# A change to a kernel

A Trainium2 kernel in raw Bass. Each change is traced through the code before it is run; then its result is given, and at the end why.

## The inputs

From the reference program:

~~~python
kernel_name = 'mk_recurrent_d1_jaxref_r4_70e197'
~~~

The reference program's inputs, by name, type and shape:

~~~text
L0_attn_input: float32 [8, 1024, 256]
L0_attn_Wq: float32 [256, 256]
L0_attn_Wk: float32 [256, 256]
L0_attn_Wv: float32 [256, 256]
L0_attn_Wo: float32 [256, 256]
L0_attn_bo: float32 [256]
L0_ffn_g1: float32 [256]
L0_ffn_w_qkv: float32 [256, 768]
L0_ffn_w_o: float32 [256, 256]
L0_ffn_g2: float32 [256]
L0_ffn_w_router: float32 [256, 8]
L0_ffn_w1: float32 [8, 256, 512]
L0_ffn_w2: float32 [8, 512, 256]
~~~

## The kernel

This version passes the check below. Parts that the changes do not touch are left out, as marked.

~~~python
from contextlib import ExitStack
import concourse.bass as bass
from concourse import mybir
FP32, BF16 = mybir.dt.float32, mybir.dt.bfloat16
I32, U32 = mybir.dt.int32, mybir.dt.uint32
ALU = mybir.AluOpType
ACT = mybir.ActivationFunctionType
AX = mybir.AxisListType
B, T, E = 8, 1024, 256
TOK = B * T
P = 128
HEADS, HD = 16, 16
GROUPS, GH = 4, 4
# ... lines 14 to 16 left out
TT = T // P
TILES = TOK // P
UNITS = 2 * B * GROUPS
UB = B * GROUPS
VW = 32
YW = HD + 1
PARTS = 3
Q_PART = (0, 0, 1, 1, 0, 2)
K_PART = (0, 1, 0, 1, 2, 0)
BANDS = len(Q_PART)
SROWS = BANDS * HD
# ... lines 28 to 30 left out
BIG = 3e38
def apart(engine, sem, value, passed):
    engine.wait_ge(sem, value)
    engine.sem_inc(passed, 1)
def looped(engine, count, body):
    body(0)
    with engine.Fori(1, count) as i:
        body(i)
# ... lines 39 to 42 left out
    def turn(b):
        for half in range(2):
            def chunk(d, half=half):
                bb, hh = b + (half + d) // 2, (half + d) % 2
                return (bb, hh, 2 * bb + hh) if not isinstance(b, int) or 0 <= bb < B else None
            for q in range(4):
                step(chunk, q)
# ... lines 50 to 57 left out
class Chain:
    def __init__(self, engine, sem, base):
        self.engine, self.sem, self.base, self.n = engine, sem, base, 0
    def __call__(self, instruction):
        self.n += 1
        instruction.then_inc(self.sem, 1)
        self.engine.wait_ge(self.sem, self.base + self.n)
NORM_STEPS = 4
def project(nc, x, w_main_t, w_qkv, g1, rope_main, rope_head, identity, xn_d, qk_d, v_d):
    with ExitStack() as ctx:
        sb = lambda name, shape, dt=FP32: ctx.enter_context(nc.sbuf_tensor("a_" + name, shape, dt))
        sem = lambda name: ctx.enter_context(nc.semaphore("a_" + name))
# ... lines 70 to 73 left out
        ident = sb("ident", [P, P])
# ... lines 75 to 82 left out
        junk = sb("junk", [P, CT, E])
# ... lines 84 to 123 left out
        with nc.Block() as block:
            @block.sync
            def _(sp):
# ... lines 127 to 140 left out
                def step(chunk, q):
# ... lines 142 to 146 left out
                    if q == 0 and chunk(-1):
                        b, half, c = chunk(-1)
                        sp.wait_ge(v_read, CT * (c + 1))
                        for a in range(2):
                            for g in range(GROUPS):
                                unit = b * GROUPS + (a * UB + g)
# ... lines 153 to 156 left out
                    at, p = ago(chunk, q, 1)
                    if at:
                        store_parts(at[0], at[1], p, 1, main_lo, main_parts, main_out)
                    at, p = ago(chunk, q, 5)
# ... lines 161 to 169 left out
            def _(pool):
                def load(b, half):
                    pool.dma_start(xin[half][:, :, :],
                                   x[chunk_rows(b, half), :].rearrange("(t p) e -> p t e", p=P)
                                   ).then_inc(x_in[half], 16)
# ... lines 175 to 185 left out
                def step(chunk, q):
# ... lines 187 to 192 left out
                    at, p = ago(chunk, q, 1)
                    if at:
                        low(at[2], p, main_mid, main_rest, main_parts, main_lo)
                    at, p = ago(chunk, q, 5)
# ... lines 197 to 213 left out
            def _(dve):
# ... lines 215 to 261 left out
                def rotate(half, c, t):
# ... lines 263 to 277 left out
                    nc.vector.tensor_tensor(qkr[half][:, t, :], ra[:, t % 2, :], rb[:, t % 2, :],
                                            ALU.add).then_inc(rotated, 1)
                def rest_of(c, q, bank, hi, lo, rest, parts, read):
# ... lines 281 to 283 left out
                    nc.vector.tensor_tensor(rest[q % 2][:, :], ps[:, bank, :], parts[q % 2][:, 0, :],
                                            ALU.subtract).then_inc(read, 1)
                def step(chunk, q):
                    if chunk(0):
                        rotate(chunk(0)[1], chunk(0)[2], q)
                    if chunk(2):
                        norms(*chunk(2), q)
                    if chunk(0):
                        rest_of(chunk(0)[2], q, 6, main_hi, main_lo, main_rest, main_parts, main_read)
                    if chunk(-1):
                        rest_of(chunk(-1)[2], q, 7, turned_hi, turned_lo, turned_rest, turned_parts, turned_read)
                run(dve, step)
            @block.scalar
            def _(act):
                act.wait_ge(vconst, 4)
                def high(c, q, bank, done, out, parts, hi):
                    act.wait_ge(done, CT * c + q + 1)
                    at_least(act, out[q % 2], 32 * (2 * c + q // 2))
                    nc.scalar.copy(parts[q % 2][:, 0, :], ps[:, bank, :]).then_inc(hi, 1)
                def middle(c, q, read, rest, parts, mid):
                    act.wait_ge(read, CT * c + q + 1)
                    nc.scalar.copy(parts[q % 2][:, 1, :], rest[q % 2][:, :]).then_inc(mid, 1)
                def step(chunk, q):
# ... lines 307 to 313 left out
                    if chunk(1):
                        _, half, c = chunk(1)
                        bank = 2 * (q % 2)
# ... lines 317 to 320 left out
                    at, p = ago(chunk, q, 1)
                    if at:
                        middle(at[2], p, main_read, main_rest, main_parts, main_mid)
                    at, p = ago(chunk, q, 5)
                    if at:
                        middle(at[2], p, turned_read, turned_rest, turned_parts, turned_mid)
                    if chunk(0):
# ... lines 328 to 331 left out
                        nc.scalar.copy(vst[half][:, :, q, :, 0:HD],
                                       ps[:, 5, :].rearrange("p (a h d) -> p a h d", a=2, d=HD)).then_inc(v_read, 1)
# ... lines 334 to 338 left out
            def _(pe):
                pe.wait_ge(w_in, 16 * 6)
                pe.wait_ge(w_ready, KC + 2)
                def step(chunk, q):
                    if chunk(1):
# ... lines 344 to 348 left out
                        for s, src in enumerate((xn[half], rx[half], xr[half])):
                            for k in range(KC):
                                col = (s * KC + k) * P
# ... lines 352 to 354 left out
                    if chunk(0):
                        _, half, c = chunk(0)
                        s = CT * c + q
                        tok = slice(q * P, (q + 1) * P)
# ... lines 359 to 366 left out
                        for a, (src, w) in enumerate(((2, w2), (0, w1))):
# ... lines 368 to 376 left out
                    if chunk(-1):
                        _, half, c = chunk(-1)
                        if q == 0:
                            pe.wait_ge(rotated, CT * (c + 1))
                        at_least(pe, turned_read, CT * c + q)
                        for t in range(CT):
                            last = nc.tensor.transpose(ps[:, 7, t * P:(t + 1) * P], qkr[half][:, t, q * P:(q + 1) * P],
                                                       ident[:, :])
                        last.then_inc(turned_done, 1)
# ... lines 386 to 427 stand in the diff
        pb = lambda name, shape: ctx.enter_context(nc.psum_tensor("b_" + name, shape, FP32))
        sem = lambda name: ctx.enter_context(nc.semaphore("b_" + name))
# ... lines 430 to 679 stand in the diff
        sem = lambda name: ctx.enter_context(nc.semaphore(f"{tag}_{name}"))
        self.nc, self.ps, self.attention, self.w_out, self.ident, self.y_d = nc, ps, attention, w_out, ident, y_d
        self.yt = [sb(f"yt{n}", [P, GROUPS, CH]) for n in range(2)]
        self.yn = [sb(f"yn{n}", [P, E]) for n in range(2)]
        self.ynt = [sb(f"ynt{n}", [P, KC, P]) for n in range(2)]
        self.rden = [sb(f"rden{n}", [P, HEADS]) for n in range(2)]
        self.y_in = [sem(f"y_in{n}") for n in range(2)]
        self.cleared = sem("cleared")
        self.flipped, self.rden_ready, self.yn_ready = sem("flipped"), sem("rden_ready"), sem("yn_ready")
# ... lines 689 to 692 left out
    def load(self, queue, b, half):
        unit = b * GROUPS + self.attention * UB
        for h in range(GH):
            queue.dma_start(self.yt[half][VW * h:VW * h + YW, :, :],
                            self.y_d[bass.ds(unit, GROUPS), h, :, half * CH:(half + 1) * CH]
                            .rearrange("g r t -> r g t")).then_inc(self.y_in[half], 16)
    def tensor(self, pe, chunk, q):
        nc, ps = self.nc, self.ps
        if chunk(0):
            b, half, c = chunk(0)
            s = CT * c + q
            if q == 0:
                pe.wait_ge(self.y_in[half], 16 * GH * (b + 1))
            at_least(pe, self.yn_ready, s - 1)
            for g in range(GROUPS):
                last = nc.tensor.transpose(ps[:, q % 2, g * P:(g + 1) * P],
                                           self.yt[half][:, g, q * P:(q + 1) * P], self.ident[:, :])
            last.then_inc(self.flipped, 1)
        at, t = ago(chunk, q, 1)
# ... lines 712 to 719 left out
        at, t = ago(chunk, q, 2)
# ... lines 721 to 728 left out
    def vector(self, dve, chunk, q):
# ... lines 730 to 734 left out
        nc.vector.reciprocal(self.rden[q % 2][:, :], y[:, :, HD]).then_inc(self.rden_ready, 1)
        dve.wait_ge(self.rden_ready, s + 1)
        at_least(dve, self.back, s - 1)
        nc.vector.tensor_tensor(self.yn[q % 2][:, :].rearrange("p (h d) -> p h d", d=HD), y[:, :, 0:HD],
                                self.rden[q % 2][:, :].rearrange("p (h o) -> p h o", o=1)
                                .broadcast_to((P, HEADS, HD)), ALU.mult).then_inc(self.yn_ready, 1)
    def scalar(self, act, chunk, q):
        at, t = ago(chunk, q, 1)
# ... lines 743 to 751 left out
def block_mid(nc, w_o, w_router, g2, identity, xn_d, y_d, z_d, h_d, logits):
    with ExitStack() as ctx:
        sb = lambda name, shape, dt=FP32: ctx.enter_context(nc.sbuf_tensor("c_" + name, shape, dt))
        sem = lambda name: ctx.enter_context(nc.semaphore("c_" + name))
# ... lines 756 to 759 left out
        ident = sb("ident", [P, P])
# ... lines 761 to 764 left out
        junk = sb("junk", [P, CT, E])
# ... lines 766 to 770 left out
        ps = ctx.enter_context(nc.psum_tensor("c_ps", [P, 8, 512], FP32))
# ... lines 772 to 775 left out
        heads = HeadsOut(nc, ctx, "c_out", ps, 0, wo, ident, y_d)
        def rows(b, half):
            return bass.ds(b * T + half * CH, CH)
        with nc.Block() as block:
            @block.sync
            def _(sp):
                for dst, src in ((wo[:, :, :], w_o.rearrange("(k p) n -> p k n", p=P)),
                                 (wr[:, :, :], w_router.rearrange("(k p) n -> p k n", p=P)),
                                 (g2c[:, :], g2), (ident[:, :], identity)):
                    sp.dma_start(dst, src).then_inc(w_in, 16)
# ... lines 786 to 819 left out
                def step(chunk, q):
                    if q == 2 and chunk(-1):
                        pool.wait_ge(ms_ready, chunk(-1)[2] + 1)
                        nc.gpsimd.tensor_tensor(out=rrms[:, :], in0=ms[:, :], in1=neghalf[:, :],
                                                op=ALU.pow).then_inc(rsq, 1)
# ... lines 825 to 850 left out
            def _(act):
                act.wait_ge(w_in, 16 * 4)
                def step(chunk, q):
                    heads.scalar(act, chunk, q)
                    if q == 1 and chunk(-2):
                        c = chunk(-2)[2]
                        act.wait_ge(h_flipped, c + 1)
                        for k in range(KC):
                            nc.scalar.activation(ht[:, k, :], ps[:, 6 + k, :], ACT.Copy,
                                                 scale=g2c[:, k:k + 1]).then_inc(ht_ready, 1)
                over_out_quarters(act, step)
            @block.vector
            def _(dve):
                heads.clear()
                def step(chunk, q):
                    heads.vector(dve, chunk, q)
                    at, t = ago(chunk, q, 2)
# ... lines 868 to 904 left out
def route(nc, ones_in, upper_in, iota_in, token_parts, slot_rows, h_d, logits, occupied, gather_row, scatter_row):
# ... lines 906 to 909 left out
    with ExitStack() as ctx:
        sb = lambda name, shape, dt=FP32: ctx.enter_context(nc.sbuf_tensor("d_" + name, shape, dt))
        sem = lambda name: ctx.enter_context(nc.semaphore("d_" + name))
# ... lines 913 to 919 left out
        probs = sb("probs", [P, EXPERTS, TILES])
# ... lines 921 to 929 left out
        top = sb("top", [P, TILES])
# ... lines 931 to 937 left out
        part = sb("part", [P, EXPERTS])
        need = sb("need", [P, EXPERTS])
        slot = sb("slot", [P, EXPERTS, TILES])
# ... lines 941 to 948 left out
        const_in, steps, exp_ready, gates_out = sem("const_in"), sem("steps"), sem("exp_ready"), sem("gates_out")
# ... lines 950 to 993 left out
                def turn(i):
                    for n in range(OH):
                        pe.wait_ge(oh_ready, OH * i + n + 1)
                        for e in range(EXPERTS):
                            w = SLOTB * VALS
                            last = nc.tensor.matmul(
                                ps[:, 3, e * w:(e + 1) * w], onehot[n][:, e, :],
                                rhs[:, bass.ds(OH * i + n, 1), e, :, :].rearrange("p t a v -> p (t a v)"),
                                start=False, stop=False, skip_group_check=True)
                        last.then_inc(oh_used, 1)
# ... lines 1004 to 1095 left out
                def turn(i):
                    for n in range(OH):
                        at_least(dve, oh_used, OH * (i - 1) + n + 1)
                        v.tensor_tensor(onehot[n][:, :, :],
                                        iota[:, :].rearrange("p (o s) -> p o s", o=1).broadcast_to((P, EXPERTS, P)),
                                        slot_t[:, bass.ds(OH * i + n, 1), :].rearrange("p t e -> p (t e)")
                                        .rearrange("p (e o) -> p e o", o=1).broadcast_to((P, EXPERTS, P)),
                                        ALU.is_equal).then_inc(oh_ready, 1)
# ... lines 1104 to 1122 left out
        sb = lambda name, shape, dt=FP32: ctx.enter_context(nc.sbuf_tensor("e_" + name, shape, dt))
        sem = lambda name: ctx.enter_context(nc.semaphore("e_" + name))
        pair = lambda name: [sem(f"{name}{n}") for n in range(2)]
        ident = sb("ident", [P, P])
# ... lines 1127 to 1135 left out
        const_in, w_in, xe_in, added = sem("const_in"), pair("w_in"), pair("xe_in"), sem("added")
# ... lines 1137 to 1143 left out
                def turn(i):
                    for n in range(2):
                        at_least(sp, down, SLOTB * (2 * i + n - 1))
                        sp.dma_start(w1[n][:, :, :], w1_in[2 * i + n, :, :].rearrange("(k p) f -> p k f", p=P)
                                     ).then_inc(w_in[n], 16)
                        sp.dma_start(w2[n][:, :, :], w2_in[2 * i + n, :, :].rearrange("(k p) f -> p k f", p=P)
                                     ).then_inc(w_in[n], 16)
# ... lines 1151 to 1251 left out
        sb = lambda name, shape, dt=FP32: ctx.enter_context(nc.sbuf_tensor("f_" + name, shape, dt))
        sem = lambda name: ctx.enter_context(nc.semaphore("f_" + name))
# ... lines 1254 to 1256 left out
        ident = sb("ident", [P, P])
# ... lines 1258 to 1265 left out
        heads = HeadsOut(nc, ctx, "f_out", ps, 1, wo, ident, y_d)
        def rows(b, half):
            return bass.ds(b * T + half * CH, CH)
# ... lines 1269 to 1274 left out
                def load(dst, src, arrived, b, half):
                    sp.dma_start(dst[half][:, :, :], src[rows(b, half), :].rearrange("(t p) e -> p t e", p=P)
                                 ).then_inc(arrived[half], 16)
# ... lines 1278 to 1301 left out
                def step(chunk, q):
                    at, t = ago(chunk, q, 3)
                    if at:
                        b, half, c = at
                        if t == 0:
                            pool.wait_ge(x_in[half], 16 * b + 16)
                            at_least(pool, out_out[half], 16 * b)
                        pool.wait_ge(gated, CT * c + t + 1)
                        nc.gpsimd.tensor_tensor(out=res[half][:, t, :], in0=s_sb[half][:, t, :],
                                                in1=xin[half][:, t, :], op=ALU.add).then_inc(res_ready, 1)
# ... lines 1312 to 1318 left out
                def step(chunk, q):
                    heads.scalar(act, chunk, q)
                    if q == 1 and chunk(0):
                        b, half, c = chunk(0)
                        act.wait_ge(z_in[half], 16 * b + 16)
                        at_least(act, gated, CT * (c - 1))
                        nc.scalar.activation(g[half][:, :, :], z[half][:, :, :], ACT.Silu).then_inc(g_ready, 1)
# ... lines 1326 to 1353 left out
    y_d = scratch("y_scratch", (UNITS, GH, YW, T))
# ... lines 1355 to 1374 left out
    row, col = np.arange(P)[:, None], np.arange(P)[None, :]
    eye = (row == col).astype(np.float32)
    mask = np.zeros((P, 512), np.float32)
# ... lines 1378 to 1422 left out
~~~

## The check

Each version is built for the chip and then run in the instruction-level simulator with its race detector on. The run must end, and the outputs must be finite and agree with the reference within bounds. A version can fail by a data race, a semaphore race, a deadlock, NaN or inf, wrong values, a read of memory that it has not written, or a refusal by the build. The simulator fills memory that was never written with NaN and refuses most reads of bytes that still belong to an earlier tile. The race detector takes semaphore waits and drains, with what follows from them, as order. Queue order serves between TensorE's matmuls and transposes, except in the row-tile case below; on another engine it does not order a compute instruction's write after an earlier compute instruction's read, whatever the distance. It also counts as data races, when nothing orders them, two engines on one PSUM bank and 32-partition quadrant, reads included; two matmuls from different row tiles of one tiling mode into one bank and quadrant; and two Pool instructions in which different Q7 cores both read or both write the same 16 partitions, the cores being counted from each operand's start partition. A wait on an engine's compute instruction covers its earlier compute instructions. Most reads of SBUF or PSUM bytes last written under another tensor's name are refused, padding included.

## Change 1, to the kernel above

~~~diff
--- before.py
+++ after.py
@@ -386,42 +386,55 @@
                 run(pe, step)
 RING = 4
 PBUFS = 4
-BANKS = 3
-MAX_TILES = [(7, 0), (0, 0), (7, 1), (1, 0), (6, 0), (2, 0), (6, 1), (3, 0), (5, 0), (5, 1), (4, 0), (4, 1)]
-MAXIMA = [(h, t, p) for h in range(GH) for t, p in MAX_TILES]
-LAST_MAX = [max(k for k, it in enumerate(MAXIMA) if it[0] == h) for h in range(GH)]
-ROWS = [0, 1]
-RD = GH // len(ROWS)
-SCORES = ([(j, half, (h,)) for j in range(4) for h in range(GH) for half in range(2)]
-          + [(j, 1, (h,)) for j in (4, 5) for h in range(GH)]
-          + [(6, 1, (0, 1)), (6, 1, (2, 3)), (7, 1, (0, 1, 2, 3))])
-LAST_SCORES = [max(g for g, it in enumerate(SCORES) if it[0] == j) for j in range(TT)]
-VALUES = [(j, half) for j in range(TT) for half in range(j // 4, 2)]
-RPU = len(SCORES) + len(ROWS)
-MPU = len(MAXIMA)
-FIRST_ROW_LAG = 5
-MAX_AHEAD = 21
-VALUES_LAG = 3
-PERIOD = ("MMSSMSMVSMSMSMMSVSMSMRVMSSMMSMVMSSMSMMSSMSMSMSMVMSSSMMSMSVMS"
-          "MSSMMVMSMSMSVMSSMSMMVMRSMVSMSMSMVMMSMSMSSMSMV")
-def unit_steps():
-    steps, n, g, row, k, m = [], 0, 0, 0, MAX_AHEAD, -VALUES_LAG
-    for kind in PERIOD:
-        if kind == "S":
-            steps.append(("scores", n, g))
-            n, g = n + 1, g + 1
-        elif kind == "R":
-            steps.append(("row", n, row))
-            n, row = n + 1, row + 1
-        elif kind == "M":
-            steps.append(("max", 1 + k // MPU, k % MPU))
-            k += 1
-        else:
-            steps.append(("values", m // len(VALUES), m % len(VALUES)))
-            m += 1
-    return steps
-STEPS = unit_steps()
-ROW_PLACES = [step[1] for step in STEPS if step[0] == "row"]
+MASK_TERM = SROWS + PARTS
+PIECES = [
+    [(0, 0, 0, 512)],
+    [(3, 0, 0, 128), (1, 0, 128, 384)],
+    [(0, 1, 0, 512)],
+    [(2, 0, 0, 256), (6, 1, 256, 256)],
+    [(1, 1, 0, 512)],
+    [(2, 1, 0, 512)],
+    [(3, 1, 0, 512)],
+    [(4, 1, 0, 512)],
+    [(7, 1, 0, 128), (5, 1, 128, 384)],
+]
+STEPS = len(PIECES)
+DIAGONAL = [s for s in range(STEPS) if any(j // 4 == half for j, half, _, _ in PIECES[s])]
+ROW_STEP, ROW_AFTER = 6, 1
+SPU = GH * STEPS + 1
+PV_LAG = 2
+GPP = 2 * 4 + 1
+GPU = GH // 2 * GPP
+SLOTS = 2
+AHEAD = 10
+def score_index(s, h):
+    return GH * s + h + (1 if (s, h) > (ROW_STEP, ROW_AFTER) else 0)
+ROW_INDEX = score_index(ROW_STEP, ROW_AFTER) + 1
+def score_uses(unit, n):
+    return 1 + SPU * unit + n
+def unit_at(i, r, d=0):
+    return i + (r + d) // RING, (r + d) % RING
+def exists(i, r):
+    return not isinstance(i, int) or 0 <= RING * i + r < UNITS
+def over_steps(engine, step):
+    for r in range(RING):
+        for s in range(STEPS):
+            step(0, r, s)
+    with engine.Fori(1, UNITS // RING - 1) as i:
+        for r in range(RING):
+            for s in range(STEPS):
+                step(i, r, s)
+    for r in range(RING):
+        for s in range(STEPS):
+            step(UNITS // RING - 1, r, s)
+    for s in range(PV_LAG):
+        step(UNITS // RING, 0, s)
+def before(i, r, s, lag):
+    d = (s - lag) // STEPS
+    return (*unit_at(i, r, d), (s - lag) % STEPS)
+def group_of(i, r, slot):
+    g = AHEAD + slot
+    return (*unit_at(i, r, 1 + g // GPU), g % GPU)
 def attend(nc, identity, causal_mask, qk_d, v_d, y_d):
     with ExitStack() as ctx:
         sb = lambda name, shape, dt=FP32: ctx.enter_context(nc.sbuf_tensor("b_" + name, shape, dt))
@@ -430,250 +443,271 @@
         qs = [sb(f"qs{r}", [P, GH, T], BF16) for r in range(RING)]
         ks = [sb(f"ks{r}", [P, GH, T], BF16) for r in range(RING)]
         vv = [sb(f"vv{r}", [P, TT, GH * VW]) for r in range(RING)]
-        yo = [sb(f"yo{r}", [P, T]) for r in range(2)]
-        probs = [sb(f"probs{r}", [P, GH, T]) for r in range(PBUFS)]
+        yo = [sb(f"yo{r}", [P, 2, 512]) for r in range(2)]
+        probs = [sb(f"probs{r}", [P, GH, 512]) for r in range(PBUFS)]
         ident_f = sb("ident_f", [P, P])
-        ident = sb("ident", [P, P], BF16)
-        mask = sb("mask", [P, 512])
-        junk = sb("junk", [P, BANKS, 512])
-        pmax = sb("pmax", [P, GH, TT, 2])
-        negm = sb("negm", [P, GH, TT])
-        nrest = sb("nrest", [P, GH, TT])
-        mparts = [sb(f"mparts{m}", [P, PARTS, RD, TT], BF16) for m in ROWS]
-        mrows = [sb(f"mrows{m}", [PARTS * RD * TT, P], BF16) for m in ROWS]
+        neg_ident = sb("neg_ident", [P, P], BF16)
+        mask_f = sb("mask_f", [P, 512])
+        mask = sb("mask", [P, 2, P], BF16)
+        block_max = [sb(f"block_max{n}", [P, GH, 5, 8]) for n in range(2)]
+        top = sb("top", [P, GH, TT])
+        rest = sb("rest", [P, GH, TT])
+        mparts = sb("mparts", [P, PARTS, GH, TT], BF16)
+        mrows = sb("mrows", [PARTS * GH * TT, P], BF16)
         acc = pb("acc", [P, 2, 512])
-        st = pb("st", [P, BANKS, 512])
-        sm = pb("sm", [P, BANKS, 512])
-        const_in, ident_ready, pmax_ready, ones_ready = (sem("const_in"), sem("ident_ready"), sem("pmax_ready"),
-                                                         sem("ones_ready"))
+        st = pb("st", [P, 2, 512])
+        sm = pb("sm", [P, 4, 512])
+        const_in, const_ready, ones_ready = sem("const_in"), sem("const_ready"), sem("ones_ready")
         qk_in, v_in = [sem(f"qk_in{r}") for r in range(RING)], [sem(f"v_in{r}") for r in range(RING)]
         y_out = [sem(f"y_out{n}") for n in range(2)]
         st_ready, st_read = sem("st_ready"), sem("st_read")
         sm_ready, sm_read = sem("sm_ready"), sem("sm_read")
         mask_done, pv_done = sem("mask_done"), sem("pv_done")
-        negm_ready, split_chain, mparts_ready = sem("negm_ready"), sem("split_chain"), sem("mparts_ready")
+        top_ready, split_chain, mparts_ready = sem("top_ready"), sem("split_chain"), sem("mparts_ready")
         y_ready, rows_in = sem("y_ready"), sem("rows_in")
-        dve_passed, pool_passed = sem("dve_passed"), sem("pool_passed")
-        def st_uses(unit, n):
-            return len(ROWS) + RPU * unit + n
-        def st_bank(n):
-            return (len(ROWS) + n) % BANKS
-        def over_units(engine, do_step):
-            def shifted(i, r, d, step):
-                do_step(i + (r + d) // RING, (r + d) % RING, step)
-            def period(i, r):
-                n = 0
-                for kind, a, b in STEPS:
-                    if kind == "scores" or kind == "row":
-                        if kind == "scores" or not isinstance(i, int) or RING * i + r + 1 < UNITS:
-                            do_step(i, r, (kind, n, b))
-                            n += 1
-                    elif not isinstance(i, int) or 0 <= RING * i + r + a < UNITS:
-                        shifted(i, r, a, (kind, b))
-            stream = [(0, k) for k in range(MPU)] + [(1, k) for k in range(MAX_AHEAD)]
-            for n, (r, k) in enumerate(stream):
-                do_step(0, r, ("max", k))
-                if n - FIRST_ROW_LAG in LAST_MAX:
-                    h = LAST_MAX.index(n - FIRST_ROW_LAG)
-                    if h % RD == RD - 1:
-                        do_step(0, -1, ("row", RPU - len(ROWS) + h // RD, h // RD))
-            for r in range(RING):
-                period(0, r)
-            with engine.Fori(1, UNITS // RING - 1) as i:
-                for r in range(RING):
-                    period(i, r)
-            for r in range(RING):
-                period(UNITS // RING - 1, r)
-            for m in range(len(VALUES) - VALUES_LAG, len(VALUES)):
-                do_step(UNITS // RING - 1, RING - 1, ("values", m))
+        pool_passed = sem("pool_passed")
         with nc.Block() as block:
             @block.sync
             def _(sp):
                 sp.dma_start(ident_f[:, :], identity).then_inc(const_in, 16)
-                sp.dma_start(mask[:, :], causal_mask).then_inc(const_in, 16)
+                sp.dma_start(mask_f[:, :], causal_mask).then_inc(const_in, 16)
                 def load(i, r):
                     unit = RING * i + r
                     for band in range(BANDS):
-                        rows = slice(band * HD, (band + 1) * HD)
+                        at = slice(band * HD, (band + 1) * HD)
                         for which, part, dst in ((0, Q_PART[band], qs[r]), (1, K_PART[band], ks[r])):
-                            sp.dma_start(dst[rows, :, :],
+                            sp.dma_start(dst[at, :, :],
                                          qk_d[unit, which, part, :, :].rearrange("(h f) t -> f h t", f=HD)
                                          ).then_inc(qk_in[r], 16)
                     sp.dma_start(vv[r][:, :, :], v_d[unit, :, :].rearrange("(t p) n -> p t n", p=P)
                                  ).then_inc(v_in[r], 16)
                 def store(i, r):
-                    sp.wait_ge(y_ready, RING * i + r + 1)
+                    sp.wait_ge(y_ready, 2 * (RING * i + r + 1))
                     for h in range(GH):
-                        sp.dma_start(y_d[RING * i + r, h, :, :], yo[r % 2][VW * h:VW * h + YW, :]
-                                     ).then_inc(y_out[r % 2], 16)
+                        sp.dma_start(y_d[RING * i + r, h, :, :], yo[r % 2][VW * h:VW * h + YW, :, :]
+                                     .rearrange("p b c -> p (b c)")).then_inc(y_out[r % 2], 16)
                 def rows(i, r):
-                    i, r = i + r // RING, r % RING
-                    unit = RING * i + r
-                    if isinstance(unit, int) and unit >= UNITS:
-                        return
-                    for m in ROWS:
-                        first = isinstance(unit, int) and unit == 0
-                        sp.wait_ge(st_read, m + 1 if first else st_uses(unit - 1, ROW_PLACES[m] + 1))
-                        for p in range(PARTS):
-                            sp.dma_start(qs[r][SROWS + p:SROWS + p + 1, RD * m:RD * (m + 1), :]
-                                         .rearrange("o h (t q) -> o (h t) q", q=P),
-                                         mrows[m][p * RD * TT:(p + 1) * RD * TT, :]).then_inc(rows_in, 16)
-                def turn(i):
-                    for r in range(RING):
-                        sp.wait_ge(pv_done, TT * (RING * i + r + 1))
-                        load(i + 1, r)
-                        store(i, r)
-                        rows(i, r + 2)
+                    for p in range(PARTS):
+                        sp.dma_start(qs[r][SROWS + p:SROWS + p + 1, :, :].rearrange("o h (t q) -> o (h t) q", q=P),
+                                     mrows[p * GH * TT:(p + 1) * GH * TT, :]).then_inc(rows_in, 16)
+                def turn(i, r):
+                    last, after, fourth = unit_at(i, r, -1), unit_at(i, r, 1), unit_at(i, r, RING - 1)
+                    if exists(*last):
+                        sp.wait_ge(pv_done, STEPS * (RING * i + r))
+                        if exists(*fourth):
+                            load(*fourth)
+                        store(*last)
+                    if exists(*after):
+                        sp.wait_ge(st_read, score_uses(RING * i + r, ROW_INDEX) + 1)
+                        rows(*after)
                 for r in range(RING):
                     load(0, r)
+                sp.wait_ge(st_read, 1)
                 rows(0, 0)
-                rows(0, 1)
-                looped(sp, UNITS // RING - 1, turn)
                 for r in range(RING):
-                    store(UNITS // RING - 1, r)
-                    rows(UNITS // RING - 1, r + 2)
+                    turn(0, r)
+                with sp.Fori(1, UNITS // RING - 1) as i:
+                    for r in range(RING):
+                        turn(i, r)
+                for r in range(RING):
+                    turn(UNITS // RING - 1, r)
+                store(UNITS // RING - 1, RING - 1)
                 for n in range(2):
                     sp.wait_ge(y_out[n], 16 * GH * UNITS // 2)
             @block.tensor
             def _(pe):
-                def do_step(i, r, step):
+                def maxima(i, r, g, bank):
                     unit = RING * i + r
-                    if step[0] == "max":
-                        k = step[1]
-                        h, t, piece = MAXIMA[k]
-                        if k == 0:
-                            pe.wait_ge(qk_in[r], 16 * 2 * BANDS * (i + 1))
-                        if not isinstance(unit, int) or MPU * unit + k >= BANKS:
-                            pe.wait_ge(sm_read, MPU * unit + k - BANKS + 1)
-                        n = min((t + 1) * P - 512 * piece, 512)
-                        nc.tensor.matmul(sm[:, k % BANKS, 0:n], qs[r][0:SROWS, h, t * P:(t + 1) * P],
-                                         ks[r][0:SROWS, h, 512 * piece:512 * piece + n], start=True,
-                                         stop=True).then_inc(sm_ready, 1)
-                    elif step[0] == "values":
-                        j, half = VALUES[step[1]]
-                        if step[1] == 0:
-                            pe.wait_ge(y_ready, unit)
-                            pe.wait_ge(v_in[r], 16 * (i + 1))
-                        if half == j // 4:
-                            pe.wait_ge(mask_done, TT * unit + j + 1)
-                        lo = max(j * P - 512 * half, 0)
+                    m, k = divmod(g, GPP)
+                    at = 2 * (g % 2) + bank
+                    out = sm[:, at, :]
+                    if g == 0 and bank == 0:
+                        pe.wait_ge(qk_in[r], 16 * 2 * BANDS * (i + 1))
+                    if bank == 0 and (not isinstance(unit, int) or GPU * unit + g >= 2):
+                        pe.wait_ge(sm_read, GPU * unit + g - 1)
+                    def dots(h, t, first, n, col, start):
+                        return nc.tensor.matmul(out[:, col:col + n], qs[r][0:SROWS, h, t * P:(t + 1) * P],
+                                                ks[r][0:SROWS, h, first:first + n], start=start, stop=True,
+                                                skip_group_check=True)
+                    blocks = out.rearrange("p (a c) -> p a c", c=P)
+                    if k == GPP - 1:
+                        dots(2 * m + bank, 3, 0, 512, 0, True)
+                        diagonal = blocks[:, 3:4, :]
+                    else:
+                        h, t = 2 * m + k // 4, 7 - k % 4
+                        if bank == 0:
+                            return dots(h, t, 0, 512, 0, True)
+                        n = (t + 1) * P - 512
+                        dots(h, t, 512, n, 0, True)
+                        if t < 7:
+                            dots(h, 6 - t, 0, 512 - n, n, False)
+                        diagonal = blocks[:, t - 4::7 - t, :] if t < 7 else blocks[:, 3:4, :]
+                    last = nc.tensor.matmul(diagonal, neg_ident[:, :], mask[:, 0:diagonal.shape[1], :],
+                                            start=False, stop=True, skip_group_check=True)
+                    if bank:
+                        last.then_inc(sm_ready, 1)
+                def row(i, r, uses, bank):
+                    if not isinstance(uses, int) or uses >= 2:
+                        pe.wait_ge(st_read, uses - 1)
+                    pe.wait_ge(mparts_ready, RING * i + r + 1)
+                    nc.tensor.matmul(st[0:PARTS * GH * TT, bank, 0:P],
+                                     mparts[:, :, :, :].rearrange("p s h t -> p (s h t)"),
+                                     neg_ident[:, :], start=True, stop=True).then_inc(st_ready, 1)
+                def scores(i, r, s, h):
+                    unit, n = RING * i + r, score_index(s, h)
+                    if s == 0 and h == 0:
+                        if isinstance(unit, int) and unit == 0:
+                            pe.wait_ge(ones_ready, RING)
+                        pe.wait_ge(rows_in, 16 * PARTS * (unit + 1))
+                    if not (isinstance(unit, int) and unit == 0 and n == 0):
+                        pe.wait_ge(st_read, score_uses(unit, n) - 1)
+                    for j, half, col, w in PIECES[s]:
+                        last = nc.tensor.matmul(st[:, score_uses(r, n) % 2, col:col + w], ks[r][0:MASK_TERM, h, j * P:(j + 1) * P],
+                                                qs[r][0:MASK_TERM, h, 512 * (half + 1) - w:512 * (half + 1)],
+                                                start=True, stop=True)
+                    last.then_inc(st_ready, 1)
+                def values(i, r, s):
+                    unit = RING * i + r
+                    if s == 0:
+                        pe.wait_ge(v_in[r], 16 * (i + 1))
+                    if s in (0, 2) and (not isinstance(unit, int) or unit > 0):
+                        pe.wait_ge(y_ready, 2 * unit - 1 + s // 2)
+                    if s in DIAGONAL:
+                        pe.wait_ge(mask_done, len(DIAGONAL) * unit + DIAGONAL.index(s) + 1)
+                    else:
+                        pe.wait_ge(st_read, score_uses(unit, score_index(s, GH - 1)) + 1)
+                    buf = (STEPS * r + s) % PBUFS
+                    for j, half, col, w in PIECES[s]:
                         for h in range(GH):
-                            last = nc.tensor.matmul(acc[VW * h:VW * (h + 1), half, lo:512],
-                                                    vv[r][:, j, VW * h:VW * (h + 1)],
-                                                    probs[j % PBUFS][:, h, 512 * half + lo:512 * (half + 1)],
-                                                    start=(j == 0), stop=(j == (3 if half == 0 else 7)))
-                        if half:
-                            last.then_inc(pv_done, 1)
-                    else:
-                        kind, n, m = step
-                        uses = st_uses(unit, n)
-                        if kind == "scores" and m == 0:
-                            if isinstance(unit, int) and unit == 0:
-                                pe.wait_ge(ones_ready, RING)
-                            pe.wait_ge(rows_in, 16 * PARTS * len(ROWS) * (unit + 1))
-                        if not isinstance(unit, int) or uses >= BANKS:
-                            pe.wait_ge(st_read, uses - BANKS + 1)
-                        if kind == "scores":
-                            j, half, heads = SCORES[m]
-                            lo = max(j * P - 512 * half, 0)
-                            w = 512 - lo
-                            for x, h in enumerate(heads):
-                                last = nc.tensor.matmul(st[:, st_bank(n), x * w:(x + 1) * w],
-                                                        ks[r][0:SROWS + PARTS, h, j * P:(j + 1) * P],
-                                                        qs[r][0:SROWS + PARTS, h, 512 * half + lo:512 * (half + 1)],
-                                                        start=True, stop=True)
-                        else:
-                            if m == 0 and isinstance(unit, int) and unit < 0:
-                                pe.wait_ge(ident_ready, 1)
-                            pe.wait_ge(mparts_ready, GH * (unit + 1) + RD * (m + 1))
-                            last = nc.tensor.matmul(st[0:PARTS * RD * TT, st_bank(n), 0:P],
-                                                    mparts[m][:, :, :, :].rearrange("p s h t -> p (s h t)"),
-                                                    ident[:, :], start=True, stop=True)
-                        last.then_inc(st_ready, 1)
-                over_units(pe, do_step)
+                            last = nc.tensor.matmul(acc[VW * h:VW * (h + 1), half, 512 - w:512],
+                                                    vv[r][:, j, VW * h:VW * (h + 1)], probs[buf][:, h, col:col + w],
+                                                    start=(j == 0), stop=((j, half) in ((2, 0), (5, 1))),
+                                                    skip_group_check=True)
+                    last.then_inc(pv_done, 1)
+                def step(i, r, s):
+                    here = exists(i, r)
+                    ahead = [group_of(i, r, SLOTS * s + k) for k in range(SLOTS)]
+                    for h in range(GH):
+                        if here:
+                            scores(i, r, s, h)
+                            if (s, h) == (ROW_STEP, ROW_AFTER) and exists(*unit_at(i, r, 1)):
+                                row(*unit_at(i, r, 1), score_uses(RING * i + r, ROW_INDEX),
+                                    score_uses(r, ROW_INDEX) % 2)
+                        gi, gr, g = ahead[h // 2]
+                        if exists(gi, gr):
+                            maxima(gi, gr, g, h % 2)
+                        if h == 1:
+                            vi, vr, vs = before(i, r, s, PV_LAG)
+                            if exists(vi, vr):
+                                values(vi, vr, vs)
+                pe.wait_ge(const_ready, 2)
+                for g in range(GPU + AHEAD):
+                    for bank in range(2):
+                        maxima(0, g // GPU, g % GPU, bank)
+                    if g == GPU + 3:
+                        row(0, 0, 0, 0)
+                over_steps(pe, step)
             @block.scalar
             def _(act):
-                def do_step(i, r, step):
+                def row(uses, bank):
+                    act.wait_ge(st_ready, uses + 1)
+                    nc.scalar.copy(mrows[:, :], st[0:PARTS * GH * TT, bank, 0:P]).then_inc(st_read, 1)
+                def out(i, r, half):
                     unit = RING * i + r
-                    if step[0] == "scores":
-                        _, n, g = step
-                        j, half, heads = SCORES[g]
-                        free = TT * unit + j - PBUFS + 1
-                        if g == 0 or SCORES[g - 1][0] != j:
-                            if not isinstance(free, int) or free > 0:
-                                act.wait_ge(pv_done, free)
-                        lo = max(j * P - 512 * half, 0)
-                        w = 512 - lo
-                        act.wait_ge(st_ready, st_uses(unit, n) + 1)
-                        nc.scalar.activation(probs[j % PBUFS][:, heads[0]:heads[-1] + 1, 512 * half + lo:512 * (half + 1)],
-                                             st[:, st_bank(n), 0:len(heads) * w].rearrange("p (h c) -> p h c", c=w),
-                                             ACT.Exp).then_inc(st_read, 1)
-                    elif step[0] == "row":
-                        _, n, m = step
-                        act.wait_ge(st_ready, st_uses(unit, n) + 1)
-                        nc.scalar.copy(mrows[m][:, :], st[0:PARTS * RD * TT, st_bank(n), 0:P]).then_inc(st_read, 1)
-                    elif step[0] == "values" and step[1] == len(VALUES) - 1:
-                        act.wait_ge(pv_done, TT * (unit + 1))
-                        if not isinstance(unit, int) or unit >= 2:
-                            act.wait_ge(y_out[r % 2], 16 * GH * (2 * i + r // 2))
-                        nc.scalar.copy(yo[r % 2][:, :], acc[:, :, :].rearrange("p b c -> p (b c)")
-                                       ).then_inc(y_ready, 1)
-                over_units(act, do_step)
+                    act.wait_ge(pv_done, STEPS * unit + (4, STEPS)[half])
+                    if half == 0 and (not isinstance(unit, int) or unit >= 2):
+                        act.wait_ge(y_out[r % 2], 16 * GH * (2 * i + r // 2))
+                    nc.scalar.copy(yo[r % 2][:, half, :], acc[:, half, :]).then_inc(y_ready, 1)
+                def step(i, r, s):
+                    unit = RING * i + r
+                    if exists(i, r):
+                        for h in range(GH):
+                            n = score_index(s, h)
+                            if h == 0:
+                                free = STEPS * unit + s - PBUFS + 1
+                                if not isinstance(free, int) or free > 0:
+                                    act.wait_ge(pv_done, free)
+                            act.wait_ge(st_ready, score_uses(unit, n) + 1)
+                            nc.scalar.activation(probs[(STEPS * r + s) % PBUFS][:, h, :],
+                                                 st[:, score_uses(r, n) % 2, :],
+                                                 ACT.Exp).then_inc(st_read, 1)
+                            if (s, h) == (ROW_STEP, ROW_AFTER) and exists(*unit_at(i, r, 1)):
+                                row(score_uses(unit, ROW_INDEX), score_uses(r, ROW_INDEX) % 2)
+                        if s == 3 + PV_LAG:
+                            out(i, r, 0)
+                    if s == PV_LAG - 1 and exists(*unit_at(i, r, -1)):
+                        out(*unit_at(i, r, -1), 1)
+                row(0, 0)
+                over_steps(act, step)
             @block.vector
             def _(dve):
-                def do_step(i, r, step):
-                    if step[0] != "max":
-                        return
-                    unit, k = RING * i + r, step[1]
-                    h, t, piece = MAXIMA[k]
-                    bank = k % BANKS
-                    n = min((t + 1) * P - 512 * piece, 512)
-                    if piece == t // 4:
-                        apart(dve, sm_ready, MPU * unit + k + 1, dve_passed)
-                        nc.vector.tensor_tensor_reduce(
-                            out=junk[:, bank, 0:n], in0=sm[:, bank, 0:n], in1=mask[:, 512 - n:512], scale=1.0,
-                            scalar=-BIG, op0=ALU.add, op1=ALU.max,
-                            accum_out=pmax[:, h, t, 1:2]).then_inc(sm_read, 1)
+                def maxima(i, r, g):
+                    unit = RING * i + r
+                    m, k = divmod(g, GPP)
+                    b, cells = 2 * (g % 2), block_max[r % 2]
+                    dve.wait_ge(sm_ready, GPU * unit + g + 1)
+                    if k == GPP - 1:
+                        to = cells[:, 2 * m:2 * m + 2, 0, 0:4]
+                        of = sm[:, b:b + 2, :].rearrange("p h (c k) -> p h c k", k=P)
                     else:
-                        dve.wait_ge(sm_ready, MPU * unit + k + 1)
-                        nc.vector.tensor_reduce(pmax[:, h, t, 0:1], sm[:, bank, 0:n], AX.X,
-                                                ALU.max).then_inc(sm_read, 1)
-                    if k == LAST_MAX[h]:
-                        dve.wait_ge(sm_read, MPU * unit + k + 1)
-                        nc.vector.tensor_reduce(negm[:, h, :], pmax[:, h, :, :], AX.X, ALU.max,
-                                                negate=True).then_inc(negm_ready, 1)
-                nc.vector.memset(pmax[:, :, :, :], -BIG).then_inc(pmax_ready, 1)
+                        to = cells[:, 2 * m + k // 4, 4 - k % 4, :]
+                        of = sm[:, b:b + 2, :].rearrange("p b (c k) -> p (b c) k", k=P)
+                    nc.vector.tensor_reduce(to, of, AX.X, ALU.max).then_inc(sm_read, 1)
+                    if g == GPU - 1:
+                        if not isinstance(unit, int) or unit > 0:
+                            dve.wait_ge(mparts_ready, unit)
+                        dve.wait_ge(sm_read, GPU * (unit + 1))
+                        for t in range(TT):
+                            of = cells[:, :, t - 3, 0:t + 1] if t >= 3 else cells[:, :, 3 - t, 7 - t:8]
+                            last = nc.vector.tensor_reduce(top[:, :, t], of, AX.X, ALU.max)
+                        last.then_inc(top_ready, 1)
+                def step(i, r, s):
+                    for k in range(SLOTS):
+                        gi, gr, g = group_of(i, r, SLOTS * s + k)
+                        if exists(gi, gr):
+                            maxima(gi, gr, g)
                 dve.wait_ge(const_in, 32)
-                nc.vector.tensor_copy(ident[:, :], ident_f[:, :]).then_inc(ident_ready, 1)
-                dve.wait_ge(pmax_ready, 1)
-                over_units(dve, do_step)
+                nc.vector.tensor_scalar(neg_ident[:, :], ident_f[:, :], -1.0, None, ALU.mult).then_inc(const_ready, 1)
+                for n in range(2):
+                    last = nc.vector.tensor_scalar(mask[:, n, :], mask_f[:, 512 - P:512], -1.0, None, ALU.mult)
+                last.then_inc(const_ready, 1)
+                for g in range(GPU + AHEAD):
+                    maxima(0, g // GPU, g % GPU)
+                over_steps(dve, step)
             @block.gpsimd
             def _(pool):
-                def do_step(i, r, step):
+                def split(i, r):
                     unit = RING * i + r
-                    if step[0] == "scores" and step[2] in LAST_SCORES:
-                        j = LAST_SCORES.index(step[2])
-                        apart(pool, st_read, st_uses(unit, step[1]) + 1, pool_passed)
-                        diag = probs[j % PBUFS][:, :, j * P:(j + 1) * P]
-                        nc.gpsimd.affine_select(out=diag, in_=diag, compare_op=ALU.is_ge, fill=0.0, base=0,
-                                                pattern=[[0, GH], [1, P]],
-                                                channel_multiplier=-1).then_inc(mask_done, 1)
-                    elif step[0] == "max" and step[1] in LAST_MAX:
-                        h = LAST_MAX.index(step[1])
-                        apart(pool, negm_ready, GH * unit + h + 1, pool_passed)
-                        chain = Chain(pool, split_chain, 3 * (GH * unit + h))
-                        part = lambda p: mparts[h // RD][:, p, h % RD, :]
-                        chain(nc.gpsimd.tensor_copy(part(0), negm[:, h, :]))
-                        chain(nc.gpsimd.tensor_tensor(out=nrest[:, h, :], in0=negm[:, h, :], in1=part(0),
-                                                      op=ALU.subtract))
-                        pool.sem_inc(pool_passed, 1)
-                        chain(nc.gpsimd.tensor_copy(part(1), nrest[:, h, :]))
-                        nc.gpsimd.tensor_tensor(out=part(2), in0=nrest[:, h, :], in1=part(1),
-                                                op=ALU.subtract).then_inc(mparts_ready, 1)
-                for r in range(RING):
-                    nc.gpsimd.memset(ks[r][SROWS:SROWS + PARTS, :, :], 1.0).then_inc(ones_ready, 1)
+                    apart(pool, top_ready, unit + 1, pool_passed)
+                    chain = Chain(pool, split_chain, 3 * unit)
+                    part = lambda p: mparts[:, p, :, :]
+                    chain(nc.gpsimd.tensor_copy(part(0), top[:, :, :]))
+                    chain(nc.gpsimd.tensor_tensor(out=rest[:, :, :], in0=top[:, :, :], in1=part(0), op=ALU.subtract))
+                    pool.sem_inc(pool_passed, 1)
+                    chain(nc.gpsimd.tensor_copy(part(1), rest[:, :, :]))
+                    nc.gpsimd.tensor_tensor(out=part(2), in0=rest[:, :, :], in1=part(1),
+                                            op=ALU.subtract).then_inc(mparts_ready, 1)
+                def diagonal(i, r, s):
+                    apart(pool, st_read, score_uses(RING * i + r, score_index(s, GH - 1)) + 1, pool_passed)
+                    cells = probs[(STEPS * r + s) % PBUFS]
+                    if len(PIECES[s]) == 1:
+                        at, pattern = cells[:, :, 0:P], [[0, GH], [1, P]]
+                    else:
+                        step = PIECES[s][1][2]
+                        at = cells[:, :, 0:2 * step].rearrange("p h (a c) -> p h a c", c=step)[:, :, :, 0:P]
+                        pattern = [[0, GH], [0, 2], [1, P]]
+                    nc.gpsimd.affine_select(out=at, in_=at, compare_op=ALU.is_ge, fill=0.0, base=0, pattern=pattern,
+                                            channel_multiplier=-1).then_inc(mask_done, 1)
+                def step(i, r, s):
+                    if s == 4 and exists(i, r) and exists(*unit_at(i, r, 1)):
+                        split(*unit_at(i, r, 1))
+                    if exists(i, r) and s in DIAGONAL:
+                        diagonal(i, r, s)
+                for n in range(RING):
+                    nc.gpsimd.memset(ks[n][SROWS:MASK_TERM, :, :], 1.0).then_inc(ones_ready, 1)
                 pool.wait_ge(ones_ready, RING)
-                over_units(pool, do_step)
+                split(0, 0)
+                over_steps(pool, step)
 class HeadsOut:
     def __init__(self, nc, ctx, tag, ps, attention, w_out, ident, y_d):
         sb = lambda name, shape, dt=FP32: ctx.enter_context(nc.sbuf_tensor(f"{tag}_{name}", shape, dt))
~~~

### Trace

1. Hunk one replaces the constants: BANKS, SCORES, PERIOD and STEPS give way to PIECES (9 steps), SPU = 4·9+1 = 37, GPU = 18, AHEAD = 10, `score_index`, `score_uses`, `exists` and `over_steps`. Hunk two rewrites `attend`. Its SBUF tiles probs, yo, block_max, top, rest, mparts, mrows, neg_ident and mask change, and its PSUM becomes acc 2, st 2 and sm 4 banks. Every engine program changes, along with semaphores st_ready/st_read, sm_ready/sm_read, pv_done, mask_done, y_ready, rows_in, top_ready and mparts_ready.

2. PSUM space: 2+2+4 = 8 banks, and the Trainium skill's page on PSUM gives 8 per partition. It fits. In SBUF, probs halves from four [P,4,1024] fp32 tiles to four [P,4,512], and block_max is small, so no sum is needed.

3. sm double buffering. Group index G uses banks 2·(G%2) and +1 (GPU is even, so `g % 2` agrees). PE waits `sm_read, GPU * unit + g - 1`, so group G-2 has been read. DVE waits `sm_ready` at G+1, and that increment sits on the last matmul of bank 1. `group_of` at slots 0..17 gives g = 10..27: unit+1 groups 10..17, then unit+2 groups 0..9. The preamble emits 28 groups (unit 0 whole, unit 1 groups 0..9). The sequence is seamless.

4. Do the packed maxima land correctly? For t=6, n=384 with its diagonal at block 2; then t=0 fills block 3 with `start=False`. The first `start=True` cleared the whole bank's bits, so that write overwrites. `blocks[:, 2::1, :]` is blocks 2 and 3. For t=5 the slice is 1::2 (blocks 1, 3), and for t=4 it is 0::3 (blocks 0, 3). `(-I)ᵀ @ (-mask)` adds the mask. Reads back: t=0 uses cell row 3, column 7; t=1 row 2, columns 6:8; t=2 row 1, columns 5:8. All match.

5. Is block_max reused too early? Unit u+2 writes it after unit u+1's last group, where DVE waits `mparts_ready, unit` = u+1, and that follows top_ready of u through Pool. This wait also orders the rewrite of `top`. Closed.

6. The mparts/mrows handoff. Pool splits unit u+1 at s=4 of unit u, after waiting on st_read values that follow the previous row's read. ACT rewrites mrows only after a row matmul that PE issues beyond `pe.wait_ge(rows_in, ...)` for the previous rows. DMA reads are therefore complete. The sign is right: top is positive and `neg_ident` negates it.

7. acc banks. Values at s=0 wait y_ready 2u-1 (half 0 of u-1 copied); s=2, the first touching half 1, waits 2u. Half 0 ends at s=3, and ACT's `out` waits pv_done 9u+4. Half 1 waits 9u+9. PE and ACT stay in separate banks. Closed by those waits.

8. probs buffers: (9r+s)%4 equals (9·unit+s)%4, since 36i is a multiple of 4. ACT waits pv_done ≥ 9u+s-3, which frees buffer s-4. Pool's diagonals: s=1 covers blocks at 0 and 128, s=3 at 0 and 256, s=8 at 0 and 128; each first block is a diagonal. Non-diagonal values wait st_read directly.

9. st numbering, first unit. Use 0 is `row(0, 0, 0, 0)`, so st_ready becomes 1 and ACT waits 1. Score n=0 of unit 0 has use 1: ACT waits 2. At (6,1), n=25 and use 26; the row is ROW_INDEX 26, use 27; (6,2) gets n=27 and use 28. Total before it: 28 increments. ACT waits 29, which PE's issue of (6,2) meets. Unit 1 starts at use 38 = 1+37. Bank parity `score_uses(r, n) % 2` holds because 37·4i is even.

10. Middle trip, i symbolic: `exists` returns True, so each unit makes 36 scores and one row, 37 in all. The counts hold through unit 62, whose row is for unit 63 (`exists(15, 3)`: 63 < 64).

11. Last trip, unit 63 (i = 15, r = 3). `unit_at(15, 3, 1)` is (16, 0), and `exists` tests 64 < 64, False. Both PE and ACT guard the row with `and exists(*unit_at(i, r, 1))`, so neither issues it. Does the numbering drop it too? `score_index` returns `GPP`-independent `GH * s + h + (1 if (s, h) > (ROW_STEP, ROW_AFTER) else 0)`, with no unit argument. It still adds 1.

12. Numbers: the base is 1+37·63 = 2332. Score (6,1) has n=25, use 2357; afterwards st_ready = 2358, and ACT reads it, st_read = 2358. Score (6,2): n=27, use 2359. PE waits `st_read, score_uses(unit, n) - 1` = 2358, met, issues, and st_ready = 2359. ACT waits `st_ready, score_uses(unit, n) + 1` = 2360. Not met.

13. Can PE supply one more? No maxima remain, since group_of names units 64 and 65. PE's next score (6,3) has n=28, use 2360, and waits st_read ≥ 2359. st_read stays at 2358, because ACT is held. Values of step 4 were issued earlier, at h=1, and do not touch st_ready. The only st_ready increments are in PE's `row` and `scores`; the only st_read ones are ACT's two. PE waits for ACT and ACT for PE, for ever. The removed code avoided this: its `n += 1` sat under the condition that skipped the row.

14. Does SP or Pool break the circle? SP at turn (15,3) does not wait for a row (`exists(*after)` is False) and only waits pv_done and y_ready. Pool waits st_read for s=7. Neither increments the st semaphores.

15. An earlier failure? SP's turns: unit u's turn waits pv_done 9u, reached at PE step 1 of unit u+0 (lag 2), then loads unit u+3 into the buffer of u-1, needed for maxima only from step 4 of unit u+1. Rows for u+1 wait for st_read past the row, and scores of u+1 wait rows_in 48(u+2). No early cycle. Operands are legal: DVE and ACT read PSUM, Pool touches only SBUF, and each matmul output stays within a bank.

16. Weighing: waits through unit 62 close, and no race or unwritten read appeared. In unit 63 the skipped row leaves the st count one short, on every schedule, and ACT and PE then block each other at step 6. The forecast is a hang near the end of `attend`.

Verdict before the run: it deadlocks (chance of passing: 3 in 100).

### Result

The version deadlocked.

~~~text
DeadlockException: Deadlock detected!
simulate(): machine quiescent with 44 timeline(s) still parked — deadlock:
  core 0 I-3703: parked on SemWait { wait: SyncWait { sync_type: semaphore, id: 160, ant_name: Some("b_y_ready"), wait_mode: sem_ge_imm, wait_value: Some(128), wait_reg: None }, receive_overhead_ns: 0 }
  core 0 I-7035: parked on SemWait { wait: SyncWait { sync_type: semaphore, id: 152, ant_name: Some("b_st_read"), wait_mode: sem_ge_imm, wait_value: Some(2359), wait_reg: None }, receive_overhead_ns: 29 }
~~~

## Trying a fix

Steps 11 to 13 found this. I-7035, waiting for `b_st_read` 2359, is PE at score (6,3) of unit 63; I-3703, waiting for `b_y_ready` 128, is SP's final store. The repair must number all four users without the absent row, so `score_index` takes the unit.

~~~diff
--- before.py
+++ after.py
@@ -408,6 +408,7 @@
 SLOTS = 2
 AHEAD = 10
-def score_index(s, h):
-    return GH * s + h + (1 if (s, h) > (ROW_STEP, ROW_AFTER) else 0)
+def score_index(s, h, unit=None):
+    rowless = isinstance(unit, int) and unit == UNITS - 1
+    return GH * s + h + (1 if (s, h) > (ROW_STEP, ROW_AFTER) and not rowless else 0)
 ROW_INDEX = score_index(ROW_STEP, ROW_AFTER) + 1
 def score_uses(unit, n):
@@ -555,5 +556,5 @@
                                      neg_ident[:, :], start=True, stop=True).then_inc(st_ready, 1)
                 def scores(i, r, s, h):
-                    unit, n = RING * i + r, score_index(s, h)
+                    unit, n = RING * i + r, score_index(s, h, RING * i + r)
                     if s == 0 and h == 0:
                         if isinstance(unit, int) and unit == 0:
@@ -576,5 +577,5 @@
                         pe.wait_ge(mask_done, len(DIAGONAL) * unit + DIAGONAL.index(s) + 1)
                     else:
-                        pe.wait_ge(st_read, score_uses(unit, score_index(s, GH - 1)) + 1)
+                        pe.wait_ge(st_read, score_uses(unit, score_index(s, GH - 1, unit)) + 1)
                     buf = (STEPS * r + s) % PBUFS
                     for j, half, col, w in PIECES[s]:
@@ -623,5 +624,5 @@
                     if exists(i, r):
                         for h in range(GH):
-                            n = score_index(s, h)
+                            n = score_index(s, h, unit)
                             if h == 0:
                                 free = STEPS * unit + s - PBUFS + 1
@@ -689,5 +690,6 @@
                                             op=ALU.subtract).then_inc(mparts_ready, 1)
                 def diagonal(i, r, s):
-                    apart(pool, st_read, score_uses(RING * i + r, score_index(s, GH - 1)) + 1, pool_passed)
+                    unit = RING * i + r
+                    apart(pool, st_read, score_uses(unit, score_index(s, GH - 1, unit)) + 1, pool_passed)
                     cells = probs[(STEPS * r + s) % PBUFS]
                     if len(PIECES[s]) == 1:
~~~

Unit 63 now numbers its scores 0 to 35: (6,2) is use 2358, for which ACT waits `st_ready` 2359, and the last is 2367. PE and ACT take the bank from the same `n`, so alternation holds. `values` of step 6 and Pool's diagonals at 7 and 8 follow the new counts. Other units are unchanged. The risk is a numeric or later-phase fault that the hang hid; the traced handoffs make it small. Chance of passing: 88 in 100.

The patched version passed the check.

The run confirms the renumbering through to the end with agreeing outputs; it was not run on a chip. The patch cures the fault: it adds no wait and gives up no overlap or part of the change. "The repair must number all four users without the absent row" is too strong. The code would also allow a filler use in unit 63, a matmul on PE and its copy on ACT, without the wait for `mparts_ready`. The hunks were tested only together.

## Why change 1 failed

The rule comes from the code: a wait on a running count is met only if as many uses are issued as it counts. An index that counts a use therefore has to share the condition under which both engines issue it. The old kernel was protected because `n += 1` stood under the same condition that skipped the row.

A chip would be harmed too: the waits cannot be met, and the Trainium skill's page on debugging hangs lists unsatisfiable semaphore waits as a cause.

The trace in hindsight. Steps 11 to 13 decided it, and they hold: the guard skips the row while the index still counts it, and the counts recount as step 12 gives them. The result agrees with step 15's finding that no earlier cycle stops the run. The patched version's pass agrees with steps 3 to 8, on packing, buffers and `acc`, as far as the simulator goes. The trace named no second fault, and none appeared once the count was mended.

To carry over. When a change replaces a running counter with a closed-form index used in semaphore waits, compute the index for each unit in which a guard skips a counted instruction (here the last), and check that the index skips it too or that a filler use is issued in its place.
